# A change to a kernel

A Trainium2 kernel in raw Bass. Each change is traced through the code before it is run; then its result is given, and at the end why.

## The inputs

From the reference program:

~~~python
kernel_name = 'mk_adaln_d2_jaxref_r8_ba14d4'
~~~

The reference program's inputs, by name, type and shape:

~~~text
L0_attn_x: float32 [32, 256, 128]
L0_attn_Wq: float32 [128, 128]
L0_attn_Wk: float32 [128, 128]
L0_attn_Wv: float32 [128, 128]
L0_attn_Wo: float32 [128, 128]
L0_attn_ln_g: float32 [128]
L0_attn_ln_b: float32 [128]
L0_attn_head_scales: float32 [8]
L0_attn_head_dirs: float32 [8, 3]
L0_ffn_gate_w: bfloat16 [32, 128]
L0_ffn_bias: float32 [32]
L0_ffn_W1: bfloat16 [32, 128, 64]
L0_ffn_W3: bfloat16 [32, 128, 64]
L0_ffn_W2: bfloat16 [32, 64, 128]
L0_ffn_sw1: bfloat16 [64, 128]
L0_ffn_sw3: bfloat16 [64, 128]
L0_ffn_sw2: bfloat16 [128, 64]
L0_c: float32 [32, 128]
L0_wmod: float32 [128, 768]
L1_attn_Wk: float32 [128, 128]
L1_attn_bk: float32 [128]
L1_attn_Wq: float32 [128, 128]
L1_attn_bq: float32 [128]
L1_attn_Wv: float32 [128, 128]
L1_attn_bv: float32 [128]
L1_attn_Wbeta: float32 [16, 128]
L1_attn_bbeta: float32 [16]
L1_attn_conv_k: float32 [128, 4]
L1_attn_conv_q: float32 [128, 4]
L1_attn_conv_v: float32 [128, 4]
L1_attn_rms_w: float32 [8]
L1_attn_Wout: float32 [128, 128]
L1_attn_bout: float32 [128]
L1_ffn_norm_scale: float32 [128]
L1_ffn_w_router: float32 [8, 128]
L1_ffn_w_up: float32 [8, 704, 128]
L1_ffn_w_down: float32 [8, 128, 352]
L1_c: float32 [32, 128]
L1_wmod: float32 [128, 768]
~~~

## The kernel

This version passes the check below. Parts that the changes do not touch are left out, as marked.

~~~python
from contextlib import ExitStack
import numpy as np
import concourse.bass as bass
from concourse import mybir
F32 = mybir.dt.float32
BF16 = mybir.dt.bfloat16
U32 = mybir.dt.uint32
ALU = mybir.AluOpType
ACT = mybir.ActivationFunctionType
AX = mybir.AxisListType
B, T, D = 32, 256, 128
N = B * T
LN_EPS = 1e-5
RMS_EPS = 1e-6
CH = 512
NCH = N // CH
BPC = CH // T
# ... lines 18 to 26 left out
E1, HID, K1 = 8, 352, 2
# ... lines 28 to 30 left out
def constants():
# ... lines 32 to 59 left out
    at = 128 * np.arange(T // 128)[None, :] + p[:, None] + 1.0
# ... lines 61 to 77 left out
def table_columns(tables):
    at, out = 0, {}
# ... lines 80 to 88 left out
class Scope(ExitStack):
# ... lines 90 to 92 left out
    def sb(self, name, shape, dt=F32):
        return self.enter_context(self.nc.sbuf_tensor(f"{self.name}_{name}", shape, dt))
    def ps(self, name, shape=(128, 512), dt=F32):
        return self.enter_context(self.nc.psum_tensor(f"{self.name}_{name}", list(shape), dt))
# ... lines 97 to 112 left out
def refine_roots(nc, dve, y, t, v, made, at):
    if at:
        dve.wait_ge(made, at)
    nc.vector.scalar_tensor_tensor(t, y, Rstd.CUBE, y, ALU.mult, ALU.mult).then_inc(made, 1)
    dve.wait_ge(made, at + 1)
    nc.vector.tensor_tensor(t, t, v, ALU.mult).then_inc(made, 1)
    dve.wait_ge(made, at + 2)
    nc.vector.scalar_tensor_tensor(t, t, -1.25 / Rstd.CUBE, t, ALU.add, ALU.mult).then_inc(made, 1)
    dve.wait_ge(made, at + 3)
    nc.vector.scalar_tensor_tensor(y, t, 1.875, y, ALU.add, ALU.mult).then_inc(made, 1)
    dve.wait_ge(made, at + 4)
    nc.vector.scalar_tensor_tensor(t, y, -0.5, y, ALU.mult, ALU.mult).then_inc(made, 1)
    dve.wait_ge(made, at + 5)
    nc.vector.tensor_tensor(t, t, v, ALU.mult).then_inc(made, 1)
    dve.wait_ge(made, at + 6)
    nc.vector.scalar_tensor_tensor(y, t, 1.5, y, ALU.add, ALU.mult).then_inc(made, 1)
PAR = 2
def load_phase(nc, dram, g):
    SIDE = PAR * TILES
    LAST = NCH // PAR - 1
    ROOT = Rstd.STEPS
    with Scope(nc, "load") as s:
# ... lines 135 to 158 left out
        k = [s.sems("rows_in0 rows_in1 rows_in2 rows_in3 unit by_channel modulated by_token unit2 by_channel2 xn x_turned passed", par) for par in range(PAR)]
# ... lines 160 to 162 left out
        both = range(PAR)
# ... lines 164 to 187 left out
        def _(pe):
# ... lines 189 to 202 left out
            def channels(i):
                for par in both:
                    pe.wait_ge(k[par].unit, i + 1)
                    if i > 0:
                        pe.wait_ge(k[par].modulated, i)
# ... lines 208 to 210 left out
            def tokens(i):
                for par in both:
                    pe.wait_ge(k[par].modulated, i + 1)
# ... lines 214 to 218 left out
                    last.then_inc(k[par].by_token, 1)
# ... lines 220 to 245 left out
        def _(act):
            def modulate(i):
                for par in both:
                    act.wait_ge(k[par].by_channel, i + 1)
                    if i > 2:
                        act.wait_ge(k[par].by_token, i - 2)
# ... lines 252 to 257 left out
                    last.then_inc(k[par].modulated, 1)
            def norm2(i):
                run = i + 1
                act.wait_ge(c.shift, run + 1)
                for par in both:
                    act.wait_ge(k[par].by_token, i + 1)
# ... lines 264 to 287 left out
        def _(dve):
# ... lines 289 to 294 left out
            def token_stats(i):
                for par in both:
                    dve.wait_ge(k[par].by_token, i + 1)
# ... lines 298 to 323 left out
            def pass_on(i):
                for par in both:
                    dve.wait_ge(k[par].modulated, i + 1)
# ... lines 327 to 333 left out
            def modulation(layer):
                dve.wait_ge(c.mod_done, layer + 1)
                nc.vector.tensor_copy(g.mod[:, layer], mod_ps[layer]).then_inc(c.mod_read, 1)
# ... lines 337 to 389 left out
NU = len(UNITS)
# ... lines 391 to 393 left out
def attention_phase(nc, dram, g):
    with Scope(nc, "attn") as s:
# ... lines 396 to 422 left out
        gated = s.sb("gated", [128, T])
# ... lines 424 to 430 left out
        by_slot = [s.sems("scored max_read att_exp", n) for n in range(2)]
        block = s.block()
        tokens = lambda b: bass.ds(b * T, T)
        both = range(GROUPS)
        def unit(b, u):
            at = NU * b + u
# ... lines 437 to 444 left out
        def _(pe):
# ... lines 446 to 448 left out
            def front_qk(b):
# ... lines 450 to 453 left out
                if b > 2:
                    pe.wait_ge(k.gated, b - 2)
# ... lines 456 to 473 left out
            def scores(b, par, u):
# ... lines 475 to 493 left out
                last.then_inc(by.scored, 1)
# ... lines 495 to 543 left out
        def _(act):
# ... lines 545 to 579 left out
            def gate(b):
                act.wait_ge(k.out_made, b + 1)
                act.wait_ge(k.x_done, b)
                nc.scalar.activation(gated[:, :], k_wide_ps[:, T:2 * T], ACT.Copy, scale=g.mod[:, 0, 2, bass.ds(b, 1)])\
                    .then_inc(k.gated, 1)
# ... lines 585 to 600 left out
        def _(dve):
# ... lines 602 to 627 left out
            def read_max(b, u):
                S, by, turn = unit(b, u)
                dve.wait_ge(by.scored, turn + 1)
# ... lines 631 to 717 left out
        def _(pool):
# ... lines 719 to 738 left out
            def add_turned(b, par):
# ... lines 740 to 745 left out
                if b > 1:
                    for u in (1, 2):
                        _, by, turn = unit(b - 2, u)
                        pool.wait_ge(by.scored, turn + 1)
# ... lines 750 to 756 left out
            def spread_queries(b, par):
                pool.wait_ge(k.q_ready, b + 1)
                if b > 1:
                    for u in (1, 2):
                        _, by, turn = unit(b - 2, u)
                        pool.wait_ge(by.scored, turn + 1)
                diagonal(q_diag[:, par], q[:, par].rearrange("p (n i) -> p n i", i=SLOT), g.t("own_scaled"), PER, SLOT)\
                    .then_inc(k.q_diag, 1)
            def add(b):
                pool.wait_ge(k.gated, b + 1)
                x = g.xT[:, tokens(b)]
                nc.gpsimd.tensor_tensor(x, x, gated[:, :], ALU.add).then_inc(k.x_done, 1)
# ... lines 769 to 825 left out
def route_phase(nc, dram, g):
    SIDE = PAR * TILES
    CHOICES = SIDE * K0
    LAST = NCH // PAR - 1
# ... lines 830 to 832 left out
    with Scope(nc, "route") as s:
# ... lines 834 to 837 left out
        before = s.sb("before", [128, 128], BF16)
# ... lines 839 to 855 left out
        mask = s.sb("mask", [128, SIDE + 1, E0], BF16)
# ... lines 857 to 870 left out
        logits, counts, slots_ps = s.ps("logits"), s.ps("counts"), s.ps("slots_ps")
        c = s.sems("w_in experts_in zeroed consts cleared zero_out centered squared var var_turned v guess newton inv unit modulated"
# ... lines 873 to 885 left out
        def _(sp):
            sp.dma_start(gate_w[:, :], dram["gate_w"]).then_inc(c.w_in, 16)
            sp.dma_start(bias[:, :], dram["gate_bias"].to_broadcast([128, E0])).then_inc(c.w_in, 16)
# ... lines 889 to 896 left out
            for i in range(0, LAST + 1):
                sp.wait_ge(c.rows_read, i + 1)
                sp.wait_ge(c.route, STEPS * (i + 1))
# ... lines 900 to 906 left out
        def _(pe):
# ... lines 908 to 920 left out
            def score_and_turn(i):
                pe.wait_ge(c.modulated, i + 1)
# ... lines 923 to 925 left out
                last.then_inc(c.logits, 1)
# ... lines 927 to 929 left out
            def count(i):
                pe.wait_ge(c.route, STEPS * i + MASKED)
                if i > 0:
                    pe.wait_ge(c.placed, i)
                    pe.wait_ge(c.counted, i)
# ... lines 935 to 939 left out
                last.then_inc(c.mask, 1)
# ... lines 941 to 967 left out
        def _(act):
# ... lines 969 to 972 left out
            def modulate(i):
# ... lines 974 to 978 left out
                last.then_inc(c.modulated, 1)
            def scores(i):
                act.wait_ge(c.logits, i + 1)
                if i > 1:
                    act.wait_ge(c.route, STEPS * (i - 1))
# ... lines 984 to 990 left out
            def weigh(i):
                at = i % 2
                act.wait_ge(c.route, STEPS * i + MASKED - 2)
# ... lines 994 to 1035 left out
        def _(dve):
# ... lines 1037 to 1039 left out
            nc.vector.memset(mask[:, SIDE, :], 0.0).then_inc(c.consts, 1)
            nc.vector.tensor_copy(before[:, :], g.t("before")).then_inc(c.consts, 1)
# ... lines 1042 to 1046 left out
            def norm(i):
# ... lines 1048 to 1061 left out
                nc.vector.transpose(inv[:, :].rearrange("p (n i) -> p n i", i=SLOT),
                                    root_y[:, :, None].to_broadcast([128, PAR * RC, SLOT])).then_inc(c.inv, 1)
                dve.wait_ge(c.inv, i + 1)
                if i > 0:
                    dve.wait_ge(c.modulated, i)
                nc.vector.tensor_tensor(unit[:, :], mid[:, :], inv[:, :], ALU.mult).then_inc(c.unit, 1)
            def choose(i):
# ... lines 1069 to 1083 left out
                then(nc.vector.tensor_tensor(by_expert[:, i % 2, 0],
                                             g.t("iota")[:, None, 0:E0].to_broadcast([128, CHOICES, E0]),
                                             chosen[:, :, :].rearrange("p j c -> p (j c)")[:, :, None].to_broadcast([128, CHOICES, E0]),
                                             ALU.is_equal))
                if i > 0:
                    dve.wait_ge(c.mask, i)
                with nc.allow_low_precision(reason="sums of one-hot rows are 0 or 1"):
                    then(nc.vector.tensor_tensor(two[:, :, :, :], onehots(i)[:, :, 0:2, :], onehots(i)[:, :, 2:4, :], ALU.add))
                    then(nc.vector.tensor_tensor(mask[:, 0:SIDE, :], two[:, :, 0, :], two[:, :, 1, :], ALU.add))
                assert then.n == MASKED
                then(nc.vector.tensor_tensor(gates[:, :, :], mask[:, 0:SIDE, :], score[:, i % 2], ALU.mult))
# ... lines 1095 to 1099 left out
                then(nc.vector.tensor_tensor(rows[:, i % 2, :, D:ROW], gates[:, :, :], total[:, :, None].to_broadcast([128, SIDE, E0]), ALU.mult))
                then(nc.vector.tensor_copy(seen[:, :], total[:, 0:1]))
            def rank(i):
                dve.wait_ge(c.mask, i + 1)
                nc.vector.tensor_tensor(place[:, :, :], counts[:, 0:SIDE * E0].rearrange("p (j e) -> p j e", e=E0),
                                        base[:, None, :].to_broadcast([128, SIDE, E0]), ALU.add).then_inc(c.placed, 1)
                dve.wait_ge(c.placed, i + 1)
                nc.vector.tensor_tensor(base[:, :], base[:, :], counts[:, SIDE * E0:WIDTH], ALU.add).then_inc(c.counted, 1)
                nc.vector.tensor_tensor(own[:, :, :, :], onehots(i), place[:, :, None, :].to_broadcast([128, SIDE, K0, E0]),
                                        ALU.mult).then_inc(c.owned, 1)
                dve.wait_ge(c.owned, i + 1)
                dve.wait_ge(c.counted, i + 1)
# ... lines 1112 to 1139 left out
def experts_phase(nc, dram, g):
    LAST = E0 // PAR - 1
    AHEAD = 8
    with Scope(nc, "exp") as s:
# ... lines 1144 to 1161 left out
        chunk = lambda i: bass.ds(i * CH, CH)
# ... lines 1163 to 1182 left out
        def _(pe):
# ... lines 1184 to 1190 left out
            def make_up(i):
# ... lines 1192 to 1194 left out
                for half in range(2):
                    for par in range(PAR):
                        at = (half * PAR + par) * 128
                        last = nc.tensor.matmul(up[i % 2][0:I0, at:at + 128], w13[:, i * PAR + par, half * I0:(half + 1) * I0],
# ... lines 1199 to 1253 left out
        def _(dve):
# ... lines 1255 to 1271 left out
            def add_shared(i):
                dve.wait_ge(c.shared, i + 1)
                for j in range(BPC):
                    b = i * BPC + j
                    x = g.xT[:, bass.ds(b * T, T)]
                    last = nc.vector.scalar_tensor_tensor(x, shared[:, j * T:(j + 1) * T], g.mod[:, 0, 5, bass.ds(b, 1)], x,
# ... lines 1278 to 1286 left out
GT = 8
def project_phase(nc, dram, g):
    LEAD = CONV - 1
    HEADS = H1
    SUMS = PAR * TILES * HEADS
    ROOT = Rstd.STEPS
    SIDE = PAR * TILES
    with Scope(nc, "proj") as s:
# ... lines 1295 to 1311 left out
        h3 = s.sb("h3", [128, 2, PAR, BPC, LEAD + T])
        pad = s.sb("pad", [128, 2, PAR, 2, BPC, LEAD + T])
# ... lines 1314 to 1323 left out
        k = [s.sems("rows_even rows_odd summed turned x_added x_even x_odd by_token unit by_channel modulated made0 made1 made2 made3"
# ... lines 1325 to 1327 left out
        LAST = NCH // PAR - 1
        cols = lambda i, par: bass.ds(i * (PAR * CH) + par * CH, CH)
        both = range(PAR)
# ... lines 1331 to 1345 left out
        def _(sp):
# ... lines 1347 to 1356 left out
            sp.dma_start(v_taps[:, :, :].rearrange("p k c -> p (k c)"), dram["v_taps"].to_broadcast([128, CONV * 128]))\
# ... lines 1358 to 1372 left out
        def _(pe):
            def turn(i):
                for par in both:
                    pe.wait_ge(k[par].summed, i + 1)
                    if i > 0:
                        pe.wait_ge(k[par].modulated, i)
# ... lines 1379 to 1381 left out
            def back(i):
                for par in both:
# ... lines 1384 to 1387 left out
                    last.then_inc(k[par].by_token, 1)
# ... lines 1389 to 1394 left out
            def make_k(i):
                for par in both:
                    pe.wait_ge(k[par].modulated, i + 1)
# ... lines 1398 to 1400 left out
            def make_q(i):
                for par in both:
                    pe.wait_ge(k[par].modulated, i + 1)
# ... lines 1404 to 1420 left out
            def sum_squares(i, n):
                if n == 0 and i > 0:
                    pe.wait_ge(c.own, i)
                for par in both:
                    pe.wait_ge((k[par].sq0, k[par].sq1)[n], i + 1)
                    for r in range(TILES):
                        first = n * SUMS + par * TILES + r
                        last = nc.tensor.matmul(sums[:, first:first + SUMS - PAR * TILES + 1:PAR * TILES], sq[:, par, 128 * r:128 * r + 128],
# ... lines 1429 to 1483 left out
        def _(act):
            def norm(i):
                act.wait_ge(c.shift, i + 1)
                for par in both:
                    act.wait_ge(k[par].by_token, i + 1)
# ... lines 1489 to 1493 left out
            def modulate(i):
                for par in both:
# ... lines 1496 to 1498 left out
                    for j in range(BPC):
                        b = i * (PAR * BPC) + par * BPC + j
                        last = nc.scalar.activation(h3[:, i % 2, par, j, LEAD:LEAD + T], front[par][:, j * T:(j + 1) * T],
                                                    ACT.Identity, scale=g.mod[:, 1, 1, bass.ds(b, 1)],
                                                    bias=g.mod[:, 1, 0, bass.ds(b, 1)])
                    last.then_inc(k[par].modulated, 1)
# ... lines 1505 to 1522 left out
            def square(i, n):
                for par in both:
# ... lines 1525 to 1527 left out
                    elif i > 0:
# ... lines 1529 to 1568 left out
        def _(dve):
            nc.vector.memset(pad[:, :, :, :, :, 0:LEAD].rearrange("p a b n j t -> p (a b n j) t"), 0.0).then_inc(c.zeroed, 1)
            nc.vector.memset(h3[:, :, :, :, 0:LEAD].rearrange("p a b j t -> p (a b j) t"), 0.0).then_inc(c.zeroed, 1)
            def prepare():
                dve.wait_ge(c.w_in, 80)
                nc.vector.tensor_copy(wb_wide[:, :, :], wb[:, :, None].to_broadcast([128, H1, DH1])).then_inc(c.wide, 1)
                nc.vector.tensor_tensor(last_bias[:, :], bias[:, 0:3], taps[:, :, LEAD], ALU.mult).then_inc(c.wide, 1)
                nc.vector.tensor_tensor(w_v[:, :, :], w[:, 2, :][:, None, :].to_broadcast([128, CONV, 128]), v_taps[:, :, :], ALU.mult)\
# ... lines 1577 to 1587 left out
            def add_experts(i):
                for par in both:
                    dve.wait_ge(k[par].turned, i + 1)
                    for j in range(BPC):
                        b = i * (PAR * BPC) + par * BPC + j
                        x = g.xT[:, bass.ds(b * T, T)]
                        last = nc.vector.scalar_tensor_tensor(x, front[par][:, j * T:(j + 1) * T],
                                                              g.mod[:, 0, 5, bass.ds(b, 1)], x, ALU.mult, ALU.add)
                    last.then_inc(k[par].x_added, 1)
            def statistics(i):
                for par in both:
                    dve.wait_ge(k[par].by_token, i + 1)
# ... lines 1600 to 1642 left out
            def invert(i):
# ... lines 1644 to 1653 left out
                nc.vector.tensor_tensor(queries, queries, g.t("inv_weight_t")[:, None, :]
                                        .to_broadcast([128, HEADS * PAR * BPC, T // 128]), ALU.mult).then_inc(c.inv_made, 1)
# ... lines 1656 to 1681 left out
        def _(pool):
# ... lines 1683 to 1687 left out
            def fix(i):
                for par in both:
# ... lines 1690 to 1693 left out
                    nc.gpsimd.tensor_tensor(v, v, v_fix[:, None, :].to_broadcast([128, BPC, LEAD]), ALU.add).then_inc(k[par].fixed, 1)
# ... lines 1695 to 1730 left out
def delta_phase(nc, dram, g):
# ... lines 1732 to 1734 left out
    BODY = 2 * GT
    BODIES = T // BODY
    QUAD = 4
# ... lines 1738 to 1743 left out
    with Scope(nc, "delta") as s:
        W = s.sb("W", [128, RING, DH1, B])
        sW = s.sb("sW", [128, RING, COLS])
        A = s.sb("A", [128, 8, COLS])
# ... lines 1748 to 1759 left out
        def by_batch(x, first, count):
            return x[:, :].rearrange("p (b t) -> p b t", t=T)[:, :, bass.ds(first, count)]
        def by_token(x, first, count):
            return by_batch(x, first, count).rearrange("p b t -> p t b")
# ... lines 1764 to 1832 left out
        def _(act):
            def rates(i, group):
# ... lines 1835 to 1837 left out
                first = BODY * i + GT * group
                nc.scalar.activation(b_ps[group % 2][:, 0:GT * B].rearrange("p (t b) -> p t b", b=B),
                                     by_token(g.bT, first, GT), ACT.Copy).then_inc(k.b_in, 1)
            def rows_of_values(group):
                if group > 1:
                    act.wait_ge(k.v_in, group - 1)
                nc.scalar.activation(v_rows[:, group % 2], by_token(g.vT, GT * group, GT), ACT.Copy).then_inc(k.v_rows, 1)
            def rows_of_keys(group):
# ... lines 1846 to 1848 left out
                nc.scalar.activation(k_rows[:, group % 2], by_token(g.kT, GT * group, GT), ACT.Copy).then_inc(k.k_rows, 1)
            def rows_of_queries(group):
# ... lines 1851 to 1853 left out
                nc.scalar.activation(q_rows[:, group % 2], by_token(g.qT, GT * group, GT), ACT.Copy).then_inc(k.q_rows, 1)
# ... lines 1855 to 1864 left out
            def scale(step):
# ... lines 1866 to 1868 left out
                nc.scalar.activation(sW[:, step % RING, :], W[:, step % RING].rearrange("p d b -> p (d b)"), ACT.Copy,
                                     scale=g.t("step")[:, bass.ds(step, 1)]).then_inc(k.scaled, 1)
            def evacuate(quad, parity):
                act.wait_ge(k.out_made, quad + 1)
                nc.scalar.activation(by_token(g.vT, QUAD * quad, QUAD),
# ... lines 1874 to 1913 left out
        def _(dve):
# ... lines 1915 to 1928 left out
            def product(i, pp, h):
# ... lines 1930 to 1934 left out
                state = W[:, (2 * pp - 1) % RING, :, some(h)][:, None, :, :].to_broadcast([128, 2, DH1, HALF])
                rate = b_ps[pp // 4][:, 2 * (pp % 4) * B:(2 * (pp % 4) + 2) * B].rearrange("p (t b) -> p t b", b=B)
                nc.vector.tensor_tensor(m1[:, h], state, rate[:, :, None, some(h)].to_broadcast([128, 2, DH1, HALF]),
                                        ALU.mult).then_inc(by_half[h].m1, 1)
            def change(i, pp, h):
# ... lines 1940 to 1943 left out
                key = k_rows[:, pair // 4 % 2, 2 * (pp % 4):2 * (pp % 4) + 2, some(h)][:, :, None, :].to_broadcast([128, 2, DH1, HALF])
# ... lines 1945 to 1958 left out
            def last_of_quad(quad):
# ... lines 1960 to 1964 left out
                at = quad % 2 * QUAD + QUAD - 1
                query = q_rows[:, quad // 2 % 2, at][:, None, :].to_broadcast([128, DH1, B])
                nc.vector.tensor_tensor(m3[:, quad % 2, QUAD - 1], A[:, at].rearrange("p (d b) -> p d b", d=DH1), query, ALU.mult)\
# ... lines 1968 to 1991 left out
        def _(pool):
# ... lines 1993 to 1999 left out
            def body(i):
                for t in range(BODY):
# ... lines 2002 to 2010 left out
                    if t % QUAD == QUAD - 1:
# ... lines 2012 to 2017 left out
                        first = t // QUAD % 2 * QUAD
                        sums = A[:, first:first + QUAD - 1].rearrange("p t (d b) -> p t d b", d=DH1)
                        query = q_rows[:, quad // 2 % 2, first:first + QUAD - 1][:, :, None, :].to_broadcast([128, QUAD - 1, DH1, B])
                        nc.gpsimd.tensor_tensor(m3[:, t // QUAD % 2, 0:QUAD - 1], sums, query, ALU.mult).then_inc(k.m3, 1)
            bodies(pool, body)
def mix_phase(nc, dram, g):
# ... lines 2024 to 2026 left out
    ROOT = Rstd.STEPS
    RMS, NORM, HEAD = slice(0, SIDE), slice(SIDE, 2 * SIDE), slice(2 * SIDE, 2 * SIDE + SIDE * HEADS)
    ROUTE = 17
    MASKED = 14
    FAR = -3.0e38
# ... lines 2032 to 2037 stand in the diff
        per_channel = s.sb("per_channel", [128, 3])
        sq = s.sb("sq", [128, 2, PAR, CH])
        stats = s.sb("stats", [128, SIDE, 6])
        moments = s.sb("moments", [128, SIDE, 2])
        root_v = s.sb("root_v", [128, HEAD.stop])
        root_y = s.sb("root_y", [128, 2, HEAD.stop])
        root_t = s.sb("root_t", [128, HEAD.stop])
        shift = s.sb("shift", [128, 2, SIDE])
        inv_t = s.sb("inv_t", [128, 128])
        pick = s.sb("pick", [128, SIDE, 128])
        on = s.sb("on", [128, PAR, CH])
        mixed = s.sb("mixed", [128, PAR, CH])
        unit = s.sb("unit", [128, PAR, TILES, D])
        h4 = s.sb("h4", [128, PAR, CH])
        rows = s.sb("rows", [128, 2, PAR, TILES, K1, ROW1])
        ids = s.sb("ids", [128, N // 128, K1], U32)
        slot = s.sb("slot", [128, N // 128 * K1], U32)
        fill = s.sb("fill", [128, 2 * E1, ROW1])
        fill_id = s.sb("fill_id", [128, 2 * E1])
        filled_to = s.sb("filled_to", [128, E1], I32)
        ints = s.sb("ints", [128, E1], I32)
        used = s.sb("used", [128, E1])
        ends = s.sb("ends", [128, E1])
# ... lines 2061 to 2064 left out
        before = s.sb("before", [128, 128], BF16)
# ... lines 2066 to 2068 left out
        best = s.sb("best", [128, SIDE, K1])
        tied = s.sb("tied", [128, SIDE, E1])
        first = s.sb("first", [128, SIDE])
        rest = s.sb("rest", [128, SIDE, E1])
        onehot = s.sb("onehot", [128, SIDE, K1, E1])
        mask = s.sb("mask", [128, SIDE + 1, E1], BF16)
        less = s.sb("less", [128, SIDE, E1 + K1])
        ex = s.sb("ex", [128, SIDE, E1 + K1])
        total = s.sb("total", [128, SIDE])
        place = s.sb("place", [128, SIDE, E1])
        own = s.sb("own", [128, SIDE, K1, E1])
        place_of = s.sb("place_of", [128, SIDE, K1])
        base = s.sb("base", [128, E1])
        mid = [s.ps(f"mid{par}") for par in range(PAR)]
        front = [s.ps(f"front{par}") for par in range(PAR)]
        rowt = [s.ps(f"rowt{par}") for par in range(PAR)]
        small = s.ps("small")
        sums = s.ps("sums")
        head_sums, narrow_ps, row_sums = sums[:, 0:128], mid[0][:, 0:128], sums[:, 256:256 + SIDE]
        logits, counts = small[:, 0:SIDE * E1], small[:, SIDE * E1:(2 * SIDE + 1) * E1]
        c = s.sems("w_in w_ready x_first x_rest up_in up_scaled down_in consts picks region filled spare_in fills_in table ids_made"
                   " heads heads_read row_sums sums_read norm_v guess newton shift stats moments narrow narrow_out"
                   " logits scored route mask placed counted owned ranked exp named slots")
        k = [s.sems("sq0 wide on out_made mixed x_added by_token unit by_channel modulated sq2 turned rows_read skipped",
                    par) for par in range(PAR)]
        sent = list(s.sems("sent0 sent1 sent2").values())
        block = s.block()
        cols = lambda i, par: bass.ds(i * (PAR * CH) + par * CH, CH)
        both = range(PAR)
        def sent_by(count, n):
            return (count - n + FLIGHT - 1) // FLIGHT
        @block.sync
        def _(sp):
            for dst, name in ((w_out[:, :], "w1_out"), (router[:, :], "router"), (per_channel[:, :], "cols1")):
                sp.dma_start(dst, dram[name]).then_inc(c.w_in, 16)
            sp.dma_start(g.keptT[:, 0:PAR * CH], g.x_kept[:, 0:PAR * CH]).then_inc(c.x_first, 16)
            sp.dma_start(g.keptT[:, PAR * CH:N], g.x_kept[:, PAR * CH:N]).then_inc(c.x_rest, 16)
# ... lines 2106 to 2111 left out
            for e in range(E1):
                end = nc.sync.value_load(filled_to[0:1, e:e + 1], min_val=0, max_val=E1 * CAP1)
                sp.dma_start(g.rows1[bass.ds(end, 128), :], fill[:, e, :]).then_inc(c.fills_in, 16)
# ... lines 2115 to 2118 left out
        def _(pe):
            def sum_heads(i):
# ... lines 2121 to 2124 left out
                for par in both:
                    pe.wait_ge(k[par].sq0, i + 1)
                    for r in range(TILES):
                        first = par * TILES + r
                        last = nc.tensor.matmul(head_sums[:, first:first + 128 - SIDE + 1:SIDE], sq[:, 0, par, 128 * r:128 * r + 128],
# ... lines 2130 to 2149 left out
            def back(i):
                for par in both:
                    pe.wait_ge(k[par].x_added, i + 1)
                    if i > 0:
                        pe.wait_ge(k[par].modulated, i)
                    x = g.keptT[:, cols(i, par)]
                    for r in range(TILES):
                        last = nc.tensor.transpose(front[par][:, 128 * r:128 * r + 128], x[:, 128 * r:128 * r + 128], g.t("ident"))
                    last.then_inc(k[par].by_token, 1)
# ... lines 2159 to 2163 left out
            def router_and_rows(i):
                if i > 0:
                    pe.wait_ge(c.counted, i)
                for par in both:
                    pe.wait_ge(k[par].modulated, i + 1)
                    if i > 0:
                        pe.wait_ge(k[par].rows_read, i)
                    for r in range(TILES):
                        j = par * TILES + r
                        h = h4[:, par, 128 * r:128 * r + 128]
                        nc.tensor.transpose(rowt[par][:, 128 * r:128 * r + 128], h, g.t("ident"))
                        last = nc.tensor.matmul(logits[:, j * E1:(j + 1) * E1], h, router[:, :], start=True, stop=True)
# ... lines 2176 to 2186 left out
            def count(i):
                pe.wait_ge(c.route, ROUTE * i + MASKED)
                if i > 0:
                    pe.wait_ge(c.placed, i)
                    pe.wait_ge(c.counted, i)
                flat = mask[:, :, :].rearrange("p j e -> p (j e)")
# ... lines 2193 to 2197 left out
                last.then_inc(c.mask, 1)
# ... lines 2199 to 2226 left out
        def _(act):
# ... lines 2228 to 2238 left out
            def norm(i):
                act.wait_ge(c.shift, i + 1)
                for par in both:
                    act.wait_ge(k[par].by_token, i + 1)
# ... lines 2243 to 2251 left out
                act.wait_ge(k[par].out_made, i + 1)
                if i > 0:
                    act.wait_ge(k[par].x_added, i)
                nc.scalar.activation(mixed[:, par, :], mid[par][:, :], ACT.Identity, bias=per_channel[:, 1:2])\
                    .then_inc(k[par].mixed, 1)
            def modulate(i, par):
# ... lines 2258 to 2264 stand in the diff
                                                ACT.Identity, scale=g.mod[:, 1, 4, bass.ds(b, 1)],
                                                bias=g.mod[:, 1, 3, bass.ds(b, 1)])
                last.then_inc(k[par].modulated, 1)
            def square(i):
                if i > 0:
                    act.wait_ge(c.row_sums, i)
                for par in both:
                    act.wait_ge(k[par].modulated, i + 1)
                    nc.scalar.activation(sq[:, 1, par, :], h4[:, par, :], ACT.Square).then_inc(k[par].sq2, 1)
            def copy_rows(i, par):
# ... lines 2275 to 2277 left out
                if i > 1:
                    for n, done in enumerate(sent):
                        act.wait_ge(done, 16 * sent_by((i - 1) * SIDE * K1, n))
                for r in range(TILES):
                    j = par * TILES + r
                    last = nc.scalar.activation(rows[:, i % 2, par, r, :, 0:D],
                                                rowt[par][:, None, 128 * r:128 * r + 128].to_broadcast([128, K1, D]),
                                                ACT.Copy, scale=root_y[:, (i + 1) % 2, j:j + 1])
                last.then_inc(k[par].rows_read, 1)
            def exps(i):
                act.wait_ge(c.route, ROUTE * i + MASKED)
                nc.scalar.activation(ex[:, :, :], less[:, :, :], ACT.Exp).then_inc(c.exp, 1)
# ... lines 2290 to 2323 left out
        def _(dve):
            nc.vector.tensor_copy(before[:, :], g.t("before")).then_inc(c.consts, 1)
            nc.vector.tensor_copy(ones[:, :], g.t("ones")).then_inc(c.consts, 1)
            nc.vector.memset(mask[:, SIDE, :], 0.0).then_inc(c.consts, 1)
# ... lines 2328 to 2371 left out
            def add_mixed(i):
                dve.wait_ge(c.x_first if i == 0 else c.x_rest, 16)
                for par in both:
                    dve.wait_ge(k[par].mixed, i + 1)
                    for j in range(BPC):
                        b = i * (PAR * BPC) + par * BPC + j
                        x = g.keptT[:, bass.ds(b * T, T)]
                        last = nc.vector.scalar_tensor_tensor(x, mixed[:, par, j * T:(j + 1) * T],
                                                              g.mod[:, 1, 2, bass.ds(b, 1)], x, ALU.mult, ALU.add)
                    last.then_inc(k[par].x_added, 1)
            def statistics(i):
                for par in both:
                    dve.wait_ge(k[par].by_token, i + 1)
                    for r in range(TILES):
                        last = nc.vector.bn_stats(stats[:, par * TILES + r, :], front[par][:, 128 * r:128 * r + 128])
                last.then_inc(c.stats, 1)
                dve.wait_ge(c.stats, i + 1)
# ... lines 2389 to 2404 stand in the diff
                    dve.wait_ge(k[par].turned, i + 1)
                nc.vector.tensor_tensor(score[:, :, :], logits.rearrange("p (j e) -> p j e", e=E1),
                                        root_y[:, (i + 1) % 2, RMS][:, :, None].to_broadcast([128, SIDE, E1]), ALU.mult).then_inc(c.scored, 1)
                dve.wait_ge(c.scored, i + 1)
                def first_best(scores, n):
                    then(nc.vector.tensor_reduce(best[:, :, n], scores[:, :, :], AX.X, ALU.max))
                    then(nc.vector.tensor_tensor(tied[:, :, :], scores[:, :, :], best[:, :, n:n + 1].to_broadcast([128, SIDE, E1]),
                                                 ALU.is_equal))
                    then(nc.vector.tensor_tensor(tied[:, :, :], tied[:, :, :], from_end[:, None, :].to_broadcast([128, SIDE, E1]),
                                                 ALU.mult))
                    if n == 0:
                        if i > 0:
                            dve.wait_ge(c.exp, i)
                        then(nc.vector.tensor_tensor(less[:, :, 0:E1], scores[:, :, :], best[:, :, 0:1].to_broadcast([128, SIDE, E1]),
                                                     ALU.subtract), wait=False)
                    then(nc.vector.tensor_reduce(first[:, :], tied[:, :, :], AX.X, ALU.max))
                    then(nc.vector.tensor_tensor(onehot[:, :, n, :], tied[:, :, :], first[:, :, None].to_broadcast([128, SIDE, E1]),
# ... lines 2422 to 2425 left out
                then(nc.vector.tensor_tensor(less[:, :, E1:E1 + K1], best[:, :, :], best[:, :, 0:1].to_broadcast([128, SIDE, K1]),
                                             ALU.subtract), wait=False)
                if i > 0:
                    dve.wait_ge(c.mask, i)
                with nc.allow_low_precision(reason="sums of one-hot rows are 0 or 1"):
                    then(nc.vector.tensor_tensor(mask[:, 0:SIDE, :], onehot[:, :, 0, :], onehot[:, :, 1, :], ALU.add), wait=False)
                return then
            def rank(i):
                dve.wait_ge(c.mask, i + 1)
                if i > 0:
                    dve.wait_ge(c.counted, i)
                nc.vector.tensor_tensor(place[:, :, :], counts[:, 0:SIDE * E1].rearrange("p (j e) -> p j e", e=E1),
                                        base[:, None, :].to_broadcast([128, SIDE, E1]), ALU.add).then_inc(c.placed, 1)
                dve.wait_ge(c.placed, i + 1)
                nc.vector.tensor_tensor(base[:, :], base[:, :], counts[:, SIDE * E1:(SIDE + 1) * E1], ALU.add).then_inc(c.counted, 1)
                nc.vector.tensor_tensor(own[:, :, :, :], onehot[:, :, :, :], place[:, :, None, :].to_broadcast([128, SIDE, K1, E1]),
                                        ALU.mult).then_inc(c.owned, 1)
                dve.wait_ge(c.owned, i + 1)
                if i > 0:
                    dve.wait_ge(c.slots, i)
                nc.vector.tensor_reduce(place_of[:, :, :], own[:, :, :, :], AX.X, ALU.add).then_inc(c.ranked, 1)
            def share(i, then):
                dve.wait_ge(c.exp, i + 1)
# ... lines 2449 to 2453 left out
                then(nc.vector.tensor_tensor(shares, ex[:, :, E1:E1 + K1], total[:, :, None].to_broadcast([128, SIDE, K1]), ALU.mult))
            def tile_table():
                table = Chain(dve, c.table, 12, 0)
                dve.wait_ge(c.counted, LAST + 1)
# ... lines 2458 to 2464 left out
                table(nc.vector.tensor_tensor(past[:, :, :], g.t("iota")[:, :, None].to_broadcast([128, TILES1, E1]),
                                              ends[:, None, :].to_broadcast([128, TILES1, E1]), ALU.is_ge))
                table(nc.vector.tensor_reduce(of_tile[:, :], past[:, :, :], AX.X, ALU.add))
                table(nc.vector.tensor_scalar(g.tile_expert[:, :], of_tile[:, :], E1 - 1.0, None, ALU.min), wait=False)
                table(nc.vector.tensor_tensor(past[:, :, :], past[:, :, :], jump[:, None, :].to_broadcast([128, TILES1, E1]), ALU.mult))
# ... lines 2470 to 2477 left out
            for b in range(-1, LAST + 2):
# ... lines 2479 to 2491 left out
                    round_of_roots(b)
                if b > 1:
                    rank(b - 1)
                if b == LAST + 1:
                    tile_table()
                if b > 1:
# ... lines 2498 to 2505 stand in the diff
                nc.gpsimd.tensor_scalar(pick[:, j, :], g.t("to_head"), g.t("less_own")[:, j:j + 1], -1.0, ALU.mult, ALU.mult)\
                    .then_inc(c.picks, 1)
            nc.gpsimd.memset(fill[:, :, :], 0.0).then_inc(c.filled, 1)
            nc.gpsimd.memset(rows[:, :, :, :, :, D + 2:ROW1].rearrange("p a b j n w -> p (a b j n) w"), 0.0).then_inc(c.ids_made, 1)
            nc.gpsimd.tensor_scalar(ids[:, :, :].rearrange("p t c -> p (t c)"), g.t("choice_row"), -128.0, None, ALU.add)\
                .then_inc(c.ids_made, 1)
            nc.gpsimd.tensor_scalar(fill_id[:, :], g.t("iota")[:, 0:2 * E1], 128.0, g.t("row_no"), ALU.mult, ALU.add)\
                .then_inc(c.ids_made, 1)
            pool.wait_ge(c.filled, 1)
# ... lines 2515 to 2520 stand in the diff
                    for n, done in enumerate(sent):
                        pool.wait_ge(done, 16 * sent_by((i - 1) * SIDE * K1, n))
                nc.gpsimd.tensor_copy(rows[:, i % 2, :, :, :, D:D + 1].bitcast(U32).rearrange("p a j n w -> p (a j n) w"),
                                      ids[:, first:first + SIDE, :].rearrange("p t c -> p (t c)")[:, :, None]).then_inc(c.named, 1)
                pool.wait_ge(c.ranked, i + 1)
                nc.gpsimd.tensor_copy(slot[:, first * K1:(first + SIDE) * K1], place_of[:, :, :].rearrange("p j c -> p (j c)"))\
                    .then_inc(c.slots, 1)
                pool.wait_ge(c.named, i + 1)
                pool.wait_ge(c.slots, i + 1)
                pool.wait_ge(c.route, ROUTE * (i + 1))
                for par in both:
                    pool.wait_ge(k[par].rows_read, i + 1)
                    for j in range(TILES):
                        for n in range(K1):
                            at = (first + par * TILES + j) * K1 + n
                            if at >= FLIGHT:
# ... lines 2537 to 2542 stand in the diff
            for n, done in enumerate(sent):
                pool.wait_ge(done, 16 * sent_by((LAST + 1) * SIDE * K1, n))
def ffn_phase(nc, dram, g):
    P = len(HC)
    RING = 16
# ... lines 2548 to 2550 left out
    with Scope(nc, "ffn") as s:
# ... lines 2552 to 2563 left out
        def _(sp):
            for n in range(TILES1):
# ... lines 2566 to 2568 left out
                sp.dma_start(xg[:, n % RING, :], g.rows1[bass.ds(row, 128), :]).then_inc(ring[n % RING].loaded, 16)
# ... lines 2570 to 2578 left out
        def _(pe):
# ... lines 2580 to 2597 left out
            def down(n):
# ... lines 2599 to 2603 left out
                for p in range(P):
                    last = nc.tensor.matmul(y_ps[par][:, 0:D], hid[:, n % 4, 128 * p:128 * p + 128],
                                            g.w_down[:, bass.ds(e * P + p, 1), :].rearrange("h o d -> h (o d)"),
# ... lines 2607 to 2619 left out
        def _(act):
# ... lines 2621 to 2626 left out
            def bring_gate(n):
# ... lines 2628 to 2630 left out
                nc.scalar.activation(w_up[:, n % 4, 1, 0:HID], g.w_up[:, bass.ds(e * 2 + 1, 1), :].rearrange("c o h -> c (o h)"),
# ... lines 2632 to 2647 left out
        def _(dve):
            nc.vector.memset(w_up[:, :, :, HID:WIDE], 0.0).then_inc(padded, 1)
            def bring_val(n):
# ... lines 2651 to 2653 left out
                nc.vector.tensor_copy(w_up[:, n % 4, 0, 0:HID], g.w_up[:, bass.ds(e * 2, 1), :].rearrange("c o h -> c (o h)"))\
# ... lines 2655 to 2679 left out
def combine_phase(nc, dram, g, out):
    DEEP = 4
    with Scope(nc, "comb") as s:
        rows = s.sb("rows", [128, DEEP, K1, TILES, D])
# ... lines 2684 to 2693 left out
        chunk = lambda c, first=0: bass.ds(first + c * CH, CH)
        by_run = lambda ap: ap.rearrange("(p r) c -> p r c", r=TILES)
        @block.sync
        def _(sp):
            for c in range(NCH):
                if c >= DEEP:
                    sp.wait_ge(k.mixed, c - DEEP + 1)
                for n in range(K1):
# ... lines 2702 to 2736 left out
        def _(dve):
# ... lines 2738 to 2742 left out
            def gate(c):
# ... lines 2744 to 2746 left out
                for j in range(BPC):
                    b = c * BPC + j
                    here = lambda ap: ap.rearrange("c (r p) -> c r p", r=TILES)[:, :, j * 128 // BPC:(j + 1) * 128 // BPC]
                    last = nc.vector.scalar_tensor_tensor(here(y[:, c % 2, :]), here(by_channel[c % 2][:, :]),
                                                          g.mod[:, 1, 5, bass.ds(b, 1)],
                                                          g.keptT[:, bass.ds(b * T, T)].rearrange("c (p r) -> c r p", r=TILES),
# ... lines 2753 to 2759 left out
def launch_arrays(inputs):
# ... lines 2761 to 2780 left out
    for gr in range(GROUPS):
        for h in range(PER):
# ... lines 2783 to 2785 left out
            for at in (BOUND + 2 * gr, BOUND + 2 * gr + 1):
                dirs[head, :GEO_D, 0, h, at] = to
                dirs[head, :GEO_D, 1, h, at] = to
# ... lines 2789 to 2802 left out
    at = np.arange(D)
    channel = DH1 * (at % H1) + 4 * (at // H1 % 2) + at // SLOT
# ... lines 2805 to 2812 left out
def build(nc, dram, out):
# ... lines 2814 to 2816 left out
    with ExitStack() as ctx:
# ... lines 2818 to 2825 left out
        g.mod = ctx.enter_context(nc.sbuf_tensor("mod", [128, 2, 6, B], F32))
# ... lines 2827 to 2848 left out
        g.keptT = g.xT
# ... lines 2850 to 2854 left out
        g.choice_rows = nc.dram_tensor("choice_rows", (K1 * N + 2 * E1 * 128, D), F32, kind="Internal").ap()
# ... lines 2856 to 2868 left out
~~~

## The check

Each version is built for the chip and then run in the instruction-level simulator with its race detector on. The run must end, and the outputs must be finite and agree with the reference within bounds. A version can fail by a data race, a semaphore race, a deadlock, NaN or inf, wrong values, a read of memory that it has not written, or a refusal by the build. The simulator fills memory that was never written with NaN and refuses most reads of bytes that still belong to an earlier tile.

## Change 1, to the kernel above

~~~diff
--- before.py
+++ after.py
@@ -2032,6 +2032,7 @@
     LAST = NCH // PAR - 1
     PIECES = 4
     FLIGHT = 3
+    SKIPS = (0, 1, 3, 5)
     with Scope(nc, "mix") as s:
         w_out = s.sb("w_out", [128, D])
         router = s.sb("router", [128, E1])
@@ -2258,7 +2259,7 @@
                 act.wait_ge(k[par].by_channel, i + 1)
                 if i > 0:
                     act.wait_ge(k[par].turned, i)
-                    act.wait_ge(k[par].skipped, i)
+                    act.wait_ge(k[par].skipped, BPC * i)
                 for j in range(BPC):
                     b = i * (PAR * BPC) + par * BPC + j
                     last = nc.scalar.activation(h4[:, par, j * T:(j + 1) * T], front[par][:, j * T:(j + 1) * T],
@@ -2389,16 +2390,6 @@
                 for j in range(SIDE):
                     last = nc.vector.bn_aggr(moments[:, j, :], stats[:, j, :])
                 last.then_inc(c.moments, 1)
-            def skip(i):
-                for par in both:
-                    dve.wait_ge(k[par].modulated, i + 1)
-                    dve.wait_ge(k[par].by_token, i + 1)
-                    for j in range(BPC):
-                        b = i * (PAR * BPC) + par * BPC + j
-                        x = g.keptT[:, bass.ds(b * T, T)]
-                        last = nc.vector.scalar_tensor_tensor(x, h4[:, par, j * T:(j + 1) * T],
-                                                              g.mod[:, 1, 5, bass.ds(b, 1)], x, ALU.mult, ALU.add)
-                    last.then_inc(k[par].skipped, 1)
             def choose(i):
                 then = Chain(dve, c.route, ROUTE, i)
                 for par in both:
@@ -2498,8 +2489,6 @@
                     share(b - 1, then)
                 if b + 1 <= LAST:
                     statistics(b + 1)
-                if 0 <= b <= LAST:
-                    skip(b)
         @block.gpsimd
         def _(pool):
             for j in range(SIDE):
@@ -2515,6 +2504,15 @@
             pool.wait_ge(c.ids_made, 3)
             nc.gpsimd.tensor_scalar(fill[:, :, D:D + 1].bitcast(U32), fill_id[:, :, None], float(K1 * N), None, ALU.add)\
                 .then_inc(c.filled, 1)
+            def skip(i, n):
+                par, j = divmod(n, BPC)
+                if j == 0:
+                    pool.wait_ge(k[par].modulated, i + 1)
+                    pool.wait_ge(k[par].by_token, i + 1)
+                b = i * (PAR * BPC) + n
+                x = g.keptT[:, bass.ds(b * T, T)]
+                nc.gpsimd.scalar_tensor_tensor(x, h4[:, par, j * T:(j + 1) * T], g.mod[:, 1, 5, bass.ds(b, 1)], x, ALU.mult, ALU.add)\
+                    .then_inc(k[par].skipped, 1)
             def send(i):
                 first = i * SIDE
                 if i > 1:
@@ -2537,6 +2535,11 @@
                                 pool.wait_ge(sent[at % FLIGHT], 16 * (at // FLIGHT))
                             nc.gpsimd.indirect_dma_start(g.rows1, bass.IndirectOffsetOnAxis(slot[:, at:at + 1], 0),
                                                          rows[:, i % 2, par, j, n, :], None).then_inc(sent[at % FLIGHT], 16)
+                            of_round = at - first * K1
+                            if i < LAST and of_round in SKIPS:
+                                skip(i + 1, SKIPS.index(of_round))
+            for n in range(PAR * BPC):
+                skip(0, n)
             for i in range(0, LAST + 1):
                 send(i)
             pool.wait_ge(c.up_scaled, PIECES)
~~~

### Trace

**1. The diff, hunk by hunk.**
- Hunk 1: adds the constant `SKIPS = (0, 1, 3, 5)`.
- Hunk 2: the ACT wait in `modulate` on `k[par].skipped` goes from `i` to `BPC * i`.
- Hunk 3: removes the DVE `skip`, which reads `h4`, `g.mod` and `g.keptT`, writes `g.keptT`, and gives one increment per `par`.
- Hunk 4: removes the DVE call `skip(b)` after `statistics(b + 1)`.
- Hunk 5: adds a Pool `skip(i, n)` on the same buffers, with one increment of `skipped` per instruction.
- Hunk 6: calls `skip(i + 1, ...)` between the indirect DMAs of `send(i)`, and four times for round 0 before the loop.

**2. Indices.** B·T = 8192, CH = 512, NCH = 16, PAR = 2, so LAST = 7. BPC = 2. TILES is in lines not shown, but `128 * r` over 512 columns gives 4, so SIDE = 8 and SIDE·K1 = 16 sends a round. `of_round = at - first * K1` equals (par·4 + j)·2 + n and runs 0 to 15, so 0, 1, 3 and 5 are each met once and give n = 0, 1, 2, 3. `divmod(n, 2)` gives (0,0), (0,1), (1,0), (1,1). The batch is `i * 4 + n`; the old one was `i*4 + par*2 + j`, the same. Round 0 comes from the loop before `send(0)`, rounds 1 to 7 from `send(0)` to `send(6)`, and `i < LAST` stops `send(7)`. Every batch is done once.

**3. The count of `skipped`.** For one `par`, rounds 0 to i−1 give 2·i increments, and `modulate(i)` waits for `BPC * i` = 2i: 2 at i = 1, 8 at i = 4, 14 at i = 7. Could an increment of round i meet that wait early? No: `skip(i, ·)` for that `par` first waits for `modulated` at i + 1, which `modulate(i)` itself makes. All increments come from one engine. The value is exact, so both halves of `h4[:, par]` have been read before ACT overwrites them.

**4. Is the Pool instruction legal?** `x` is `g.keptT`, an alias of `g.xT`, which the SP DMA fills, so it is SBUF; `h4` and `g.mod` are `sb` / `sbuf_tensor`. No operand is in PSUM, which the Trainium skill's PSUM page forbids to GpSimd. All are F32 with 128 partitions and 256 columns, and the scalar is `[128, 1]`. The kernel's printed Pool compute instructions are `tensor_tensor`, `tensor_scalar` (with a `[128, 1]` scalar), `memset` and `tensor_copy`. Whether the builder takes `scalar_tensor_tensor` on Pool the Trainium skill does not say; this stays a residual doubt.

**5. Is `keptT` ordered across engines?** DVE's `add_mixed(i)` writes the same columns and its last instruction increments `x_added`. PE's `back(i)` waits for `x_added` i + 1, transposes `x`, and increments `by_token`. Pool waits for `by_token` i + 1 of the same `par` before j = 0, and its second instruction follows on the same queue. So DVE write, PE read and Pool write form a chain. The load into `keptT` is waited for by `add_mixed` (`x_first` or `x_rest`). `h4` is covered by `modulated`, incremented by the last of ACT's two in-order writes. The other `h4` readers, PE in `router_and_rows` and ACT in `square`, only read. Within Pool each core keeps to its own partitions and successive skips touch different columns, so the skill's caution about cores running ahead does not bite.

**6. What did DVE's removed waits protect?** The old `skip(b)` made DVE wait for `modulated` and `by_token` at b + 1. Just before it, `statistics(b + 1)` waits for `by_token` b + 2, and `back(b + 1)` waits for `modulated` b + 1 for each `par`. So while b + 1 ≤ 7 the removed waits were implied. At b = 7 there is no `statistics(8)`. The round that follows (b = 8) writes `root_y` at a parity last read by ACT in `copy_rows(5)`, since (5 + 1) % 2 = 0. `choose(6)`, needed before `rank(6)`, has waited for `turned` 7, made by `router_and_rows(6)`, which waited for `rows_read` 6, that is `copy_rows(5)`. That read is ordered without `skip`. The remaining lines of `round_of_roots` are left out.

**7. Deadlock at round 0.** Pool waits for `modulated` 1 before `send(0)`. Does `modulate(0)` need a later Pool instruction? Its printed waits are `by_channel` and, for i > 0 only, `turned` and `skipped`. Pool's `picks`, `filled` and `ids_made` work stands earlier. DVE waits for `c.slots` in `rank` from i = 1 on. Round 0 therefore does not wait for `send(0)`.

**8. Deadlock in the middle, i = 3.** `send(3)` has written `named` and `slots`, waited for `route` 68 and `rows_read` 4, issued DMA 0, and then waits for `modulated` 5 from `modulate(4)`. That needs `turned` 4 and `skipped` 8; the latter is rounds 0 to 3, the last of which was issued in `send(2)`. `rank(4)` needs `slots` 4, made already in `send(3)`. ACT's `copy_rows(4)` waits for the sends of rounds 0 to 2, all issued. `copy_rows(5)` needs the sends of round 3, but it reads `rowt` of round 5, which comes after `modulate(5)`.

**9. The reverse dependency.** `modulate(5)` needs `skip(4, ·)` inside `send(3)`, which needs `share(3)` through `route`, and `copy_rows(3)`. `copy_rows(3)` precedes anyway: `modulate(5)` waits for `turned` 5, `router_and_rows(4)` waits for `rows_read` 4. `share(3)` stands at DVE iteration b = 4. The first DVE iteration to need `modulate(5)` is b = 5, where `statistics(6)` stands. `share(3)` also needs `exps(3)` on ACT; `norm(5)` needs a later DVE iteration's `shift`, so `exps(3)` cannot sit behind `modulate(5)` in a version that ran. No cycle shows. ACT's loop order itself is left out.

**10. The end.** At i = 7 `send(7)` does no skip; `skip(7, ·)` was in `send(6)`. Its `keptT` columns are next read in later phases, after this `Block` ends. The interleaved Pool work does not alter the `sent` semaphores: DMA `at` still waits for 16·(at // 3).

**11. Weighing.** Counts, batches and cross-engine orders close, and no cycle appears. The riskiest new access is Pool's write of `g.keptT` after DVE's add and PE's transpose; `pool.wait_ge(k[par].by_token, i + 1)` closes it. The forecast is a pass, with the builder's acceptance of `scalar_tensor_tensor` on Pool the main doubt and the unseen loop orders a lesser one.

Verdict before the run: it passes the check (chance of passing: 80 in 100).

### Result

The version was refused by the build.

~~~text
ValueError: I-24719: Engine Pool is invalid for TensorScalarPtr instruction. Must be DVE. A scalar_tensor_tensor runs only on the Vector engine (DVE), and the compiler refuses the program. Use nc.vector.scalar_tensor_tensor
  line 2859, in build: mix_phase(nc, dram, g)
  line 2492, in mix_phase: @block.gpsimd
  line 2542, in _: skip(0, n)
  line 2514, in skip: nc.gpsimd.scalar_tensor_tensor(x, h4[:, par, j * T:(j + 1) * T], g.mod[:, 1, 5, bass.ds(b, 1)], x, ALU.mult, ALU.add)\
~~~

## Trying a fix

Step 4 left exactly this doubt open: the build (I-24719) refuses Pool's `scalar_tensor_tensor` in `skip(0, n)`. The repair needs forms that Pool already runs: `tensor_scalar` into a scratch tile, since `h4` has other readers, then `tensor_tensor`, with waits around the scratch. No other printed Pool line slips.

~~~diff
--- before.py
+++ after.py
@@ -2051,4 +2051,5 @@
         unit = s.sb("unit", [128, PAR, TILES, D])
         h4 = s.sb("h4", [128, PAR, CH])
+        skip_part = s.sb("skip_part", [128, T])
         rows = s.sb("rows", [128, 2, PAR, TILES, K1, ROW1])
         ids = s.sb("ids", [128, N // 128, K1], U32)
@@ -2091,5 +2092,5 @@
                    " heads heads_read row_sums sums_read norm_v guess newton shift stats moments narrow narrow_out"
                    " logits scored route mask placed counted owned ranked exp named slots")
-        k = [s.sems("sq0 wide on out_made mixed x_added by_token unit by_channel modulated sq2 turned rows_read skipped",
+        k = [s.sems("sq0 wide on out_made mixed x_added by_token unit by_channel modulated sq2 turned rows_read skip_scaled skipped",
                     par) for par in range(PAR)]
         sent = list(s.sems("sent0 sent1 sent2").values())
@@ -2512,6 +2513,11 @@
                 b = i * (PAR * BPC) + n
                 x = g.keptT[:, bass.ds(b * T, T)]
-                nc.gpsimd.scalar_tensor_tensor(x, h4[:, par, j * T:(j + 1) * T], g.mod[:, 1, 5, bass.ds(b, 1)], x, ALU.mult, ALU.add)\
-                    .then_inc(k[par].skipped, 1)
+                if b > 0:
+                    chunk, half = divmod(b - 1, BPC)
+                    pool.wait_ge(k[chunk % PAR].skipped, BPC * (chunk // PAR) + half + 1)
+                nc.gpsimd.tensor_scalar(skip_part[:, :], h4[:, par, j * T:(j + 1) * T], g.mod[:, 1, 5, bass.ds(b, 1)], None, ALU.mult)\
+                    .then_inc(k[par].skip_scaled, 1)
+                pool.wait_ge(k[par].skip_scaled, BPC * i + j + 1)
+                nc.gpsimd.tensor_tensor(x, x, skip_part[:, :], ALU.add).then_inc(k[par].skipped, 1)
             def send(i):
                 first = i * SIDE
~~~

Both instruction forms already stand on Pool. The add waits for its product, and each product waits for the previous add, so `skip_part` is never overwritten early; `skipped` still rises by `BPC` a round and now covers the `h4` read through the add. The new waits count only earlier Pool work. The risks are 1 KiB more SBUF per partition, two more semaphores, and an order in left-out lines that the refusal hid. Chance of passing: 84 in 100.

The patched version passed the check.

The pass confirms that Pool takes both replacement instructions and that the scratch tile and semaphores fit; the patched version was not run on a chip. The patch cures the fault and keeps the skip on Pool between the sends. It gives up the single fused instruction for two with a wait between them. No run shows whether the patch needs the wait on `skipped` before each product. Scaling on ACT, as `gate` does in `attention_phase`, is another possible repair; it was not tried.

## Why change 1 failed

The rule that decides the case comes from the build's message: a `scalar_tensor_tensor` is an instruction of the Vector engine alone. Before the change the same arithmetic stood in DVE's `skip` as `nc.vector.scalar_tensor_tensor`, and that engine made it legal. The diff moved the call to the Pool block with only the prefix changed. The refusal came before any simulation, so that version's counts, orders and waits went untested.

On a chip. The build refuses this version, so no program exists and nothing reaches a chip.

The trace in hindsight. Step 4 met the place and left it open as "a residual doubt". It checked memory, dtype and shape and listed the printed Pool compute instructions without finding this one, yet step 11 still weighed the doubt as a minority chance.

The printed code leaned the other way. Before the change every printed `scalar_tensor_tensor` is on `nc.vector`. `attention_phase` also splits a like job: ACT makes `gated` with a `scale` from `g.mod`, and Pool's `add` is only a `tensor_tensor`. That is strong evidence, though not a stated rule.

Step 6 also states that round b = 8 writes a particular parity of `root_y`; the lines of `round_of_roots` are left out, so that was assumed. The counts of steps 2, 3 and 8 recount correctly, and the patched version keeps the same `skipped` counts and placement. The trace named no second fault, and the run of the patched version showed none.

To carry over. When an instruction moves to another engine, check that the engine accepts that very instruction, not only its memories and shapes; `scalar_tensor_tensor` runs only on DVE. An instruction that the printed code never issues on the new engine, with a like job split elsewhere into a product on ACT and an add on Pool, deserves heavy weight.
